# Three relational graph convolutions, two graph convolutions, four graph-attention layers

A Trainium2 kernel in raw Bass, and a series of changes to it. Each change is traced through the code, then its result is given.

The kernel counts edges into adjacency blocks with one-hot matmuls, runs three relational and two plain graph convolutions over 625 nodes in five blocks of 125, and then four attention layers, Q0 to Q3. In an attention layer PE writes GEMM blocks into PSUM, ACT copies them to SBUF, and DVE reduces them to per-head scores. Per head, PE broadcasts a score row (`max_row`), DVE takes the masked maximum (`largest`, `columns`), PE broadcasts two shifted rows (`rows_of`), and ACT copies these (`read_rows`) and exponentiates them (`exps`). DVE forms the probabilities (`tops`, `probs`) and PE sums the weighted features (`sum_block`). Each engine runs its own program, and counting semaphores that rise across all layers order them, with `head0` and `P0` as the offsets of a layer.

## The inputs

The reference program's inputs, by name, type and shape:

~~~text
x: float32 [625, 768]
src: int32 [10000]
dst: int32 [10000]
edge_type_4: int32 [10000]
L0_gnn_W1: float32 [4, 768, 768]
L0_gnn_root1: float32 [768, 768]
L0_gnn_b1: float32 [768]
L0_gnn_W2: float32 [4, 768, 768]
L0_gnn_root2: float32 [768, 768]
L0_gnn_b2: float32 [768]
L0_gnn_W3: float32 [4, 768, 768]
L0_gnn_root3: float32 [768, 768]
L0_gnn_b3: float32 [768]
L1_gnn_W1: float32 [768, 768]
L1_gnn_b1: float32 [768]
L1_gnn_W2: float32 [768, 768]
L1_gnn_b2: float32 [768]
L2_gnn_W1: float32 [768, 1024]
L2_gnn_a_src1: float32 [4, 256]
L2_gnn_a_dst1: float32 [4, 256]
L2_gnn_b1: float32 [1024]
L2_gnn_g1: float32 [1024]
L2_gnn_be1: float32 [1024]
L2_gnn_Wr1: float32 [768, 1024]
L2_gnn_br1: float32 [1024]
L2_gnn_W2: float32 [1024, 768]
L2_gnn_a_src2: float32 [1, 768]
L2_gnn_a_dst2: float32 [1, 768]
L2_gnn_b2: float32 [768]
L2_gnn_g2: float32 [768]
L2_gnn_be2: float32 [768]
L2_gnn_Wr2: float32 [1024, 768]
L2_gnn_br2: float32 [768]
L3_gnn_W1: float32 [768, 768]
L3_gnn_a_src1: float32 [8, 96]
L3_gnn_a_dst1: float32 [8, 96]
L3_gnn_b1: float32 [768]
L3_gnn_W2: float32 [768, 768]
L3_gnn_a_src2: float32 [1, 768]
L3_gnn_a_dst2: float32 [1, 768]
L3_gnn_b2: float32 [768]
~~~

## The kernel

This version passes the check below. Parts that the changes do not touch are left out, as marked.

~~~python
from contextlib import ExitStack
import concourse.bass as bass
from concourse import mybir
F32 = mybir.dt.float32
F32R = mybir.dt.float32r
BF16 = mybir.dt.bfloat16
FP16 = mybir.dt.float16
I32 = mybir.dt.int32
I16 = mybir.dt.int16
ALU = mybir.AluOpType
ACT = mybir.ActivationFunctionType
N = 625
D = 768
E = 10000
BP = 125
NB = N // BP
KC = D // 128
HW = 384
NREL = 4
RLAYERS = 3
PAIR_BASE = 4096
ET = E // BP
SWEEP = 27
CHUNKS = -(-ET // SWEEP)
ETP = SWEEP * CHUNKS
HID = 1024
HEADS2, C2 = 4, 256
HEADS3, C3 = 8, 96
WRING = 10
OH_RING = 3
RAW = 5
NEG = -1.0e30
LN_EPS = 1e-5
SLOPE = 0.2
L0_CHUNKS = 2 * KC * (NREL + 1)
PIECES1 = [(0, 384), (384, 384), (768, 256)]
PIECES = [(0, 384), (384, 384)]
K8 = HID // 128
def gemm_chunks(k, pieces):
    return k * len(pieces)
BASE_L1 = RLAYERS * L0_CHUNKS
BASE_L2 = BASE_L1 + 2 * gemm_chunks(KC, PIECES)
BASE_L2B = BASE_L2 + 2 * gemm_chunks(KC, PIECES1)
BASE_L3 = BASE_L2B + 2 * gemm_chunks(K8, PIECES)
NCHUNKS = BASE_L3 + 2 * gemm_chunks(KC, PIECES)
READ_ROWS = {(3, 0): 0, (4, 0): 1, (2, 1): 0}
ACT_SPLITS = (BASE_L2 + WRING - 1) // WRING * WRING
AHEAD = WRING - 1
class Attention:
    def __init__(self, before, heads, c, k, pieces, residual, chunk, loops):
        g = before
        self.index = g.index + 1 if g else 0
        self.heads, self.c, self.k, self.pieces, self.residual, self.chunk = heads, c, k, pieces, residual, chunk
        self.loops = loops
        self.w = c + 1
        if heads == 1:
            self.groups = [[(0, HW, HW + 1, 0)], [(0, 0, HW, 0)]]
        else:
            n = 512 // self.w
            n = max(i for i in range(1, n + 1) if heads % i == 0)
            self.groups = [[(h, h * self.w, self.w, (h - h0) * self.w) for h in range(h0, h0 + n)]
                           for h0 in range(0, heads, n)]
        self.per_group = len(self.groups[0])
        self.ring = 3 if self.index == 0 else 5
        self.gemm0 = g.gemm0 + len(g.banks) if g else 0
        self.head0 = g.head0 + g.heads if g else 0
        self.group0 = g.group0 + len(g.groups) if g else 0
        self.used0 = g.used0 + (g.heads * NB - len(g.groups) if g.heads > 1 else 0) if g else 0
        n = len(pieces)
        self.banks = [b % 8 for b in range(NB * n)] + (list(range(NB)) * n if residual else [])
        self.end = chunk + (2 if residual else 1) * n * k
        self.max_at = {0: {15: 0, 22: 1}, 1: {11: 0}, 2: {3: 0}}.get(self.index, {})
        self.rows_at = {0: {19: 0, 26: 1}, 1: {17: 0}, 2: {5: 0}}.get(self.index, {})
        self.first = min(heads, 2)
        self.half = heads // 2 if self.index == 2 else heads
    def rows_col(self, h):
        return 2 * 512 if self.index == 2 and h == 0 else 5 * 512
    def free_count(self, i):
        last = [j for j in range(i) if self.banks[j] == self.banks[i]]
        return self.gemm0 + last[-1] + 1 if last else 0
    def used_count(self, h, k):
        return self.used0 + h * NB + k + 1 - h // self.per_group
Q0 = Attention(None, HEADS2, C2, KC, PIECES1, True, BASE_L2, True)
Q1 = Attention(Q0, 1, D, K8, PIECES, True, BASE_L2B, True)
Q2 = Attention(Q1, HEADS3, C3, KC, PIECES, False, BASE_L3, False)
Q3 = Attention(Q2, 1, D, KC, PIECES, False, BASE_L3 + 2 * KC, False)
class Memory:
    def __init__(self, nc):
        base = (nc.sbuf_base + 63) // 64 * 64
        def at(name, shape, dt, offset):
            return nc.alloc_sbuf_tensor_at(name, shape, dt, offset=base + offset)
# ... lines 92 to 119 left out
        self.sweep = at("sweep_sums", [128, 2, NB, N], I32, ah)
        self.odd = at("sweep_odd", [128, 2, N], I32, ah + 25024)
        self.oh_src = at("onehot_src", [128, OH_RING, N], BF16, ah + 30080)
        self.oh_dst = at("onehot_dst", [128, OH_RING, N], BF16, ah + 35136)
        self.iota = at("iota", [128, N], FP16, ah + 40192)
        edges = ah + 41472
        self.edges_i = at("edges_int", [128, 3, ET], I32, edges)
        self.src_f = at("src_f", [128, ETP], F32, edges + 960)
        self.dst_f = at("dst_f", [128, ETP], F32, edges + 1312)
        self.typ_f = at("typ_f", [128, ETP], F32, edges + 1664)
        self.val_f = at("val_f", [128, ETP], F32, edges + 2016)
        self.tmp_f = at("tmp_f", [128, ETP], F32, edges + 2368)
        self.dstp_f = at("dst_of_pair", [128, 2, ETP], F32, edges + 2720)
        self.inv = [at(f"inv_degree{r}", [128, N], F32, ah + 39520 + 2528 * r) for r in range(NREL - 1)]
        self.inv.append(at("inv_degree3", [128, N], F32, tail))
        self.stats = at("ln_stats", [128, NB, 2, 6], F32, small)
        self.mv = at("ln_mean_var", [128, NB, 2], F32, small + 256)
        self.std = at("ln_std", [128, NB], F32, small + 320)
        self.dinv = at("gcn_dinv", [128, NB], F32, small + 384)
        self.deg = at("gcn_deg", [128, NB], F32, small + 448)
        self.xres = at("x_residual", [128, NB, D], F32, ah)
        self.ch = at("gcn_counts_hi", [128, NB, N], F32R, ah + 15360)
        self.cl = at("gcn_counts_lo", [128, NB, N], F32R, ah + 27904)
        self.cf = at("gcn_counts", [128, NB, N], F32, ah + 56416)
        self.bias1 = at("gcn_bias", [128, 2, D], F32, bias)
        self.diag = at("mask_diagonal", [128, BP], F32, ah + 68928)
        self.feat = at("features", [128, 1028 * NB], F32, ah + 15360)
        self.resid = at("residual_product", [128, NB, HID], F32, ah + 35936)
        self.prob = at("probs", [128, 5, N], F32, ah + 56416)
# ... lines 149 to 152 left out
        self.cnt_loop = at("counts_loops", [128, NB, N], I16, bias)
        self.par = [at("par0", [128, HID], F32, h), at("par1", [128, HID], F32, tail),
                    at("par2", [128, HID], F32, ah + 56416 + 7520), at("par3", [128, HID], F32, x + 40000)]
        self.par0b = at("par0b", [128, D], F32, h + 3072)
        self.xh8 = at("x8T_hi", [128, K8, N], F32R, x)
        self.xl8 = at("x8T_lo", [128, K8, N], F32R, x + 20000)
        cols = small + 512
        (self.al_src, self.al_dst, self.al_src2, self.al_max, self.row1, self.row2, self.al_sum) = (
            at(n, [128, NB, HEADS3], F32, cols + 160 * i) for i, n in enumerate(
                ("al_src", "al_dst", "al_src_slope", "al_max", "row_steep", "row_flat", "al_sum")))
        self.z = at("z", [128, NB, 4], F32, cols + 160 * 7)
        self.shift = at("ln_shift", [128, NB], F32, cols + 160 * 7 + 96)
        self.flat = [at("flat0", [128, 2, N], F32, x + 30016), at("flat1", [128, 2, N], F32, ah + 30912)]
        self.max_scratch = at("max_scratch", [128, N], F32, bias + 6272)
def program(nc, x, src, dst, etype, weights, rgcn_bias, gcn_bias, vec, out):
    ctx = ExitStack()
    with ctx:
        nc.disable_value_cache = True
        mem = Memory(nc)
        ps = ctx.enter_context(nc.psum_tensor("psum", [128, 8 * 512], F32))
        def sem(name):
            return ctx.enter_context(nc.semaphore(name))
        consts_ready = sem("consts_ready")
# ... lines 176 to 221 left out
        UNITS = 2 * NB
        T_L1 = UNITS * (1 + RLAYERS)
        H_LAYER = 2 * NREL * NB
        H_L1 = RLAYERS * H_LAYER
        TAIL = N - 512
        SWEEP_BANKS = [(5, 512, N), (6, 512, N)] + [(m, 0, 512) for m in range(NB)]
        XRES_AT, BIAS1_AT = 175, 190
        MASK_HALVES = ((0, 3 * BP), (3 * BP, N))
        def bank(b, a=0, e=512, p=BP):
            return ps[0:p, b * 512 + a:b * 512 + e]
        def rows(t, m, a, e):
            return t[0:BP, m, a:e]
        def nodes(m):
            return slice(m * BP, (m + 1) * BP)
        def unit(k, m, i):
            return [(c, m) for c in range(i * (k // 2), (i + 1) * (k // 2))]
        def unit_out(t, u):
            return t[:, u[0][0]:u[-1][0] + 1, nodes(u[0][1])]
        def unit_in(b, u):
            return ps[:, b * 512:b * 512 + len(u) * BP].rearrange("p (c n) -> p c n", c=len(u))
        def unit_bank(m, i):
            return 5 + (2 * m + i) % 3
        block = ctx.enter_context(nc.Block())
        gemm_done = sem("gemm_done")
        gemm_read = sem("gemm_read")
        params_loaded = sem("params_loaded")
        al_ready = sem("al_ready")
        max_row_done = sem("max_row_done")
        max_done = sem("max_done")
        top_ready = sem("top_ready")
        cols_ready = sem("cols_ready")
        rows_done = sem("rows_done")
        rows_read = sem("rows_read")
        exp_done = sem("exp_done")
        prob_ready = sem("prob_ready")
        prob_used = sem("prob_used")
        part_done = sem("part_done")
        part_read = sem("part_read")
        bias_added = sem("bias_added")
# ... lines 261 to 265 left out
        T_Q = [T_L1 + (1 + i) * UNITS for i in range(4)]
        def score_pieces(off):
            for m in range(NB):
                a, e = off + m * BP, off + (m + 1) * BP
                cut = -(-(a + 1) // 512) * 512
                for p, q in ((a, min(e, cut)), (cut, e)):
                    if q > p:
                        yield m, p, q, p - a, q - a
        def feat(q, m, h0=0, h1=None):
            v = mem.feat[0:BP, 0:NB * q.heads * q.w].rearrange("p (m h w) -> p m h w", m=NB, h=q.heads)
            return v[:, m, h0:q.heads if h1 is None else h1, 0:q.c]
        def feat_flat(q, m, a, e):
            v = mem.feat[0:BP, 0:NB * q.heads * q.w].rearrange("p (m n) -> p m n", m=NB)
            return v[:, m, a:e]
# ... lines 280 to 287 left out
        def blocks_at(step):
            t = [0, 1] if step == 0 else [step + 1] if step + 1 < (NREL - 1) * NB else []
            return [(1 + i // NB, i % NB) for i in t]
        def in_steps(*stages):
            for step in range(NB + max(lag for _, lag in stages)):
                for stage, lag in stages:
                    if 0 <= step - lag < NB:
                        stage(step - lag)
        @block.sync
        def _(sp):
# ... lines 298 to 300 left out
            sp.dma_start(mem.bias0[0:BP, :, :].rearrange("p l d -> p (l d)"),
                         rgcn_bias.rearrange("(a l) d -> a (l d)", a=1).to_broadcast([BP, RLAYERS * D])
                         ).then_inc(bias_loaded, 16)
            def load(c, slot, first=False):
                if not first:
                    sp.wait_ge(w_lo_ready, c - RAW + 1)
                sp.dma_start(mem.raw[:, slot, :], weights[bass.ds(c, 1), :, :].rearrange("a p n -> p (a n)")
                             ).then_inc(raw_loaded[slot], 16)
            for c in range(RAW):
                load(c, c, first=True)
            with sp.Fori(1, XRES_AT // RAW) as i:
                for slot in range(RAW):
                    load(i * RAW + slot, slot)
            sp.wait_ge(agg_used, (2 * RLAYERS - 1) * (NREL * NB - 1) + 2 * NB)
            sp.dma_start(mem.xres[0:BP, :, :], x.rearrange("(m p) d -> p m d", p=BP)).then_inc(res_loaded, 16)
            with sp.Fori(XRES_AT // RAW, BIAS1_AT // RAW) as i:
# ... lines 317 to 328 left out
            for m in range(NB):
                sp.wait_ge(normed[5], m + 1)
                sp.dma_start(o[:, m, :], mem.xres[0:BP, m, :]).then_inc(stored, 16)
            sp.wait_ge(stored, 16 * NB)
        @block.gpsimd
        def _(pool):
# ... lines 335 to 342 left out
            for r in (2, 3, 0, 1):
                nc.gpsimd.memset(mem.cnt[:, r, :, :], 0.0).then_inc(zeroed, 1)
            def split(c, slot, raw_slot, turn, first=False):
                if not first:
                    pool.wait_ge(w_used, c - WRING + 1)
# ... lines 348 to 355 left out
            def split_loop(c0, c1):
                with pool.Fori(c0 // WRING, c1 // WRING) as i:
                    for j in range(WRING):
                        split(i * WRING + j, j, j % RAW, i * (WRING // RAW) + j // RAW + 1)
            def split_lo(c0, c1):
                for c in range(c0, c1):
                    pool.wait_ge(w_hi_ready, c + 1)
                    nc.gpsimd.tensor_tensor(mem.wl[:, c % WRING, :], mem.raw[:, c % RAW, :],
                                            mem.wh[:, c % WRING, :].bitcast(F32), ALU.subtract).then_inc(w_lo_ready, 1)
# ... lines 365 to 386 left out
        def _(act):
# ... lines 388 to 393 left out
            def read_sweep(done, free, s):
                for j, (b, a, e) in enumerate(SWEEP_BANKS):
# ... lines 396 to 402 left out
                    else:
                        o, i = mem.sweep[0:BP, s, b, 0:512], bank(b)
                    nc.scalar.activation(o, i, ACT.Copy).then_inc(sweep_read, 1)
            def h_hi(i, slot, scale=None):
                act.wait_ge(h_done, i + 1)
                if scale is None:
# ... lines 409 to 419 left out
            act.wait_ge(decoded, CHUNKS * 40 + 20 + 1)
            nc.scalar.activation(mem.ctot[0:BP, :, :], mem.cnt[0:BP, 0, :, :], ACT.Copy).then_inc(ctot_begun, 1)
            def adjacency_hi(r, m):
                act.wait_ge(adj_scaled, r * NB + m + 1)
                nc.scalar.activation(mem.ah[0:BP, r, m, :], mem.cnt[0:BP, r, m, :], ACT.Copy).then_inc(adj_hi_ready, 1)
            for m in range(NB):
                adjacency_hi(0, m)
# ... lines 427 to 441 left out
            def std(n):
                def stage(m):
                    act.wait_ge(var_ready[n], m + 1)
                    t = mem.std[0:BP, m:m + 1]
                    nc.scalar.activation(t, t, ACT.Sqrt).then_inc(std_ready[n], 1)
                return stage
            def norm(n, source, dest):
                def stage(m):
                    act.wait_ge(shift_ready[n], m + 1)
                    nc.scalar.activation(dest(m), source(m), ACT.Identity, bias=mem.shift[0:BP, m:m + 1],
                                         scale=mem.std[0:BP, m:m + 1]).then_inc(normed[n], 1)
                return stage
            def hi(t, k, dst, func=ACT.Copy):
                return lambda m: turn_hi(t, k, dst, func, m)
            def x_nat(m):
                return mem.xn[0:BP, m, :]
            def x_res(m):
                return mem.xres[0:BP, m, :]
            def gcn_hi(m):
                if m == 0:
                    act.wait_ge(out_read, RLAYERS * 10)
                nc.scalar.activation(mem.ch[0:BP, m, :], mem.cf[0:BP, m, :], ACT.Copy).then_inc(gcn_hi_ready, 1)
            def degree_root(m):
                if m == 0:
                    act.wait_ge(gdeg_ready, 1)
                    nc.scalar.activation(mem.deg[0:BP, :], mem.deg[0:BP, :], ACT.Sqrt).then_inc(gsqrt_ready, 1)
# ... lines 468 to 470 left out
            for layer in range(2):
                for i in range(2 * NB):
                    h_hi(H_L1 + layer * 2 * NB + i, i % 2, mem.dinv[0:BP, i % NB:i % NB + 1])
                if layer == 0:
                    for m in range(NB):
                        turn_hi(T_L1, KC, mem.xh, ACT.Relu, m)
            def load_row(name, row, width):
                act.dma_start(row[0:BP, 0:width],
                              vec[name].rearrange("(a n) -> a n", a=1).to_broadcast([BP, width])
                              ).then_inc(params_loaded, 16)
            chunks_split = [ACT_SPLITS]
            def split_hi(end):
                for c in range(chunks_split[0], min(end, NCHUNKS)):
                    act.wait_ge(raw_loaded[c % RAW], 16 * (c // RAW + 1))
                    act.wait_ge(w_used, c - WRING + 1)
                    nc.scalar.activation(mem.wh[:, c % WRING, :], mem.raw[:, c % RAW, :], ACT.Copy
                                         ).then_inc(w_hi_ready, 1)
                chunks_split[0] = max(chunks_split[0], min(end, NCHUNKS))
            def attention(q, later):
                n = len(q.pieces)
                flat = mem.flat[0 if q.index == 0 else 1]
                def read_rows(h):
                    act.wait_ge(rows_done, q.head0 + h + 1)
                    if h >= 2:
                        act.wait_ge(exp_done, 2 * (q.head0 + h - 1) * NB)
                    a = q.rows_col(h)
                    nc.scalar.activation(mem.rows[0:BP, h % 2, :], ps[0:BP, a:a + 2 * N], ACT.Copy
                                         ).then_inc(rows_read, 1)
                def exps(j):
                    h, k = j // NB, j % NB
                    if k == 0:
                        act.wait_ge(rows_read, q.head0 + h + 1)
                        act.wait_ge(cols_ready, q.head0 + h + 1)
                    if j >= 3:
                        act.wait_ge(prob_ready, q.head0 * NB + j - 2)
                    nc.scalar.activation(mem.score[0:BP, j % 3, :], mem.rows[0:BP, h % 2, 0:N], ACT.Exp,
                                         bias=mem.al_src[0:BP, k, h:h + 1]).then_inc(exp_done, 1)
                    if j >= 2:
                        act.wait_ge(top_ready, q.head0 * NB + j - 1)
                    nc.scalar.activation(flat[0:BP, j % 2, :], mem.rows[0:BP, h % 2, N:2 * N], ACT.Exp,
                                         bias=mem.al_src2[0:BP, k, h:h + 1]).then_inc(exp_done, 1)
                for g, bank_ in enumerate(q.banks):
# ... lines 513 to 527 left out
                    ins.then_inc(gemm_read, 1)
                    if m == NB - 1 and piece == n:
                        act.wait_ge(al_ready, (q.head0 + q.heads) * 2 * NB)
                        for args in later:
                            load_row(*args)
                    if m == NB - 1 and (piece, q.index) in READ_ROWS:
                        read_rows(READ_ROWS[piece, q.index])
                    if q.residual and g == len(q.banks) - NB - 1:
                        for j in range(3):
                            exps(j)
                if not q.residual:
                    read_rows(0)
                for j in range(3 if q.residual else 0, q.heads * NB):
                    h, k = j // NB, j % NB
                    split_hi(min(chunks_split[0] + 2, q.end + AHEAD))
                    exps(j)
                    if k == 3 and h + 1 < q.heads and h + 1 not in q.rows_at.values():
                        read_rows(h + 1)
                split_hi(q.end + AHEAD)
            par = mem.par
            act.wait_ge(out_done, RLAYERS * 10 + 4 * NB)
            for args in (("L2_gnn_a_src1", par[0], HID), ("L2_gnn_a_dst1", par[1], HID)):
                load_row(*args)
            in_steps((std(1), 0), (norm(1, x_nat, x_res), 1), (hi(T_Q[0], KC, mem.xh), 2))
            act.wait_ge(counts_kept, 1)
            for args in (("L2_gnn_be1", par[2], HID), ("L2_gnn_br1", par[3], HID)):
# ... lines 554 to 563 left out
            def q1_out(m):
                return feat_flat(Q1, m, 0, D)
# ... lines 566 to 570 left out
            def elu_exp(m):
                act.wait_ge(part_read, (Q2.group0 + 1) * NB + m + 1)
                nc.scalar.activation(mem.feat[0:BP, m * D:(m + 1) * D], mem.resid[0:BP, m, 0:D], ACT.Exp
                                     ).then_inc(elu_out, 1)
# ... lines 575 to 580 left out
        def _(dve):
            steps = [0]
            def link(ins):
                steps[0] += 1
                ins.then_inc(vchain, 1)
                dve.wait_ge(vchain, steps[0])
# ... lines 587 to 632 left out
            with dve.Fori(0, CHUNKS) as c:
                for p in range(2):
                    for t in range(SWEEP):
                        n, slot = p * SWEEP + t, (p * SWEEP + t) % OH_RING
                        dve.wait_ge(onehot_used, c * (2 * SWEEP) + max(n - OH_RING + 2, 0) + 1)
                        col = bass.ds(c * SWEEP + t, 1)
                        nc.vector.tensor_scalar(mem.oh_src[0:BP, slot, :], mem.iota[0:BP, :], mem.src_f[0:BP, col],
                                                mem.val_f[0:BP, col], ALU.is_equal, ALU.mult)
                        nc.vector.tensor_scalar(mem.oh_dst[0:BP, slot, :], mem.iota[0:BP, :], mem.dstp_f[0:BP, p, col],
                                                None, ALU.is_equal).then_inc(onehot_ready, 1)
                        if 2 <= t < 22:
                            if t == 2:
                                dve.wait_ge(zeroed, 2 * p + 2)
                                dve.wait_ge(sweep_read, c * 14 + 7 * p + 1)
                            decode(1 - p, t - 2, c * 40 + (20 * p + t - 2))
            dve.wait_ge(sweep_read, CHUNKS * 14 + 1)
            for k in range(20):
                decode(1, k, CHUNKS * 40 + k)
            def row3(ap):
                return ap.unsqueeze(1).to_broadcast([BP, NB, N])
            dve.wait_ge(decoded, CHUNKS * 40 + 20 + 1)
            for r in range(NREL):
                dve.wait_ge(degree_done, r + 1)
                nc.vector.tensor_scalar(mem.inv[r][0:BP, :], ps[0:BP, r * 1024:r * 1024 + N], 1.0, None, ALU.max
                                        ).then_inc(inv_ready, 1)
            dve.wait_ge(inv_ready, NREL)
            def inverse(r, a=0, e=N):
                inv = mem.inv[r][0:BP, a:e]
                link(nc.vector.reciprocal(inv, inv))
            def scale(r, m):
                c = mem.cnt[0:BP, r, m, :]
                if r:
                    link(nc.vector.tensor_tensor(mem.ctot[0:BP, m, :], mem.ctot[0:BP, m, :], c, ALU.add))
                nc.vector.tensor_tensor(c, c, mem.inv[r][0:BP, :], ALU.mult).then_inc(adj_scaled, 1)
            def adjacency_lo(r, m):
                dve.wait_ge(adj_hi_ready, r * NB + m + 1)
                nc.vector.tensor_tensor(mem.al[0:BP, r, m, :], mem.cnt[0:BP, r, m, :],
                                        mem.ah[0:BP, r, m, :].bitcast(F32), ALU.subtract).then_inc(adj_lo_ready, 1)
            inverse(0)
            dve.wait_ge(ctot_begun, 1)
            for m in range(NB):
                scale(0, m)
            inverse(1)
            for m in range(NB):
                adjacency_lo(0, m)
            inverse(2)
            def h_lo(i, slot, scale=None):
                dve.wait_ge(h_hi_ready, i + 1)
                o, p, h = mem.hl[0:BP, slot, :], bank(5 + slot, 0, HW), mem.hh[0:BP, slot, :].bitcast(F32)
                if scale is None:
                    nc.vector.tensor_tensor(o, p, h, ALU.subtract).then_inc(h_lo_ready, 1)
                else:
                    nc.vector.scalar_tensor_tensor(o, p, scale, h, ALU.mult, ALU.subtract).then_inc(h_lo_ready, 1)
            def x_nat(m, a=0, e=D):
                return mem.xn[0:BP, m, a:e]
            def x_res(m, a=0, e=D):
                return mem.xres[0:BP, m, a:e]
            def stat(m, f, source):
                return nc.vector.bn_stats(mem.stats[0:BP, m, f, :], source)
            def var(n, m):
                link(nc.vector.bn_aggr(mem.mv[0:BP, m, :], mem.stats[0:BP, m, :, :]))
                nc.vector.tensor_scalar(mem.std[0:BP, m:m + 1], mem.mv[0:BP, m, 1:2], LN_EPS, None, ALU.add
                                        ).then_inc(var_ready[n], 1)
            def shift(n):
                def stage(m):
# ... lines 698 to 700 left out
                    nc.vector.scalar_tensor_tensor(mem.shift[0:BP, m:m + 1], mem.mv[0:BP, m, 0:1], -1.0, t,
                                                   ALU.mult, ALU.mult).then_inc(shift_ready[n], 1)
                return stage
            def lo(t, k=KC, relu=False):
                dst = (mem.xh, mem.xl) if k == KC else (mem.xh8, mem.xl8)
                return lambda m: turn_lo(t, k, *dst, relu, m)
            def res_first_half(m, bias_row):
                link(nc.vector.tensor_tensor(x_nat(m, 0, HW), x_nat(m, 0, HW), x_res(m, 0, HW), ALU.add))
                stat(m, 0, x_nat(m, 0, HW))
                link(nc.vector.tensor_tensor(x_res(m, HW), x_res(m, HW), bias_row, ALU.add))
# ... lines 711 to 718 left out
            def second_half(l):
                for i in range(H_LAYER // 2, H_LAYER):
                    h_lo(l * H_LAYER + i, i % 2)
                in_steps((rgcn_sums(l, 1), 0), (lo(l * UNITS + UNITS, relu=True), 2))
# ... lines 723 to 764 left out
            def degrees(m):
                if m == 0:
                    dve.wait_ge(gdeg_done, 1)
                    nc.vector.tensor_copy(mem.deg[0:BP, :], bank(7, 0, NB)).then_inc(gdeg_ready, 1)
            def inverse_root(m):
                if m == 0:
                    dve.wait_ge(gsqrt_ready, 1)
                    nc.vector.reciprocal(mem.dinv[0:BP, :], mem.deg[0:BP, :]).then_inc(dinv_ready, 1)
            def gcn_lo(m):
                dve.wait_ge(gcn_hi_ready, m + 1)
                nc.vector.tensor_tensor(mem.cl[0:BP, m, :], mem.cf[0:BP, m, :], mem.ch[0:BP, m, :].bitcast(F32),
                                        ALU.subtract).then_inc(gcn_lo_ready, 1)
# ... lines 777 to 795 left out
            def gcn_sums(layer, f, m, plus):
                n = RLAYERS * 10 + (layer * 2 + f) * NB + m + 1
                dve.wait_ge(out_done, n)
                nc.vector.scalar_tensor_tensor(x_nat(m, f * HW, (f + 1) * HW), bank(m, 0, HW), mem.dinv[0:BP, m:m + 1],
                                               plus, ALU.mult, ALU.add).then_inc(out_read, 1)
                return n
            for layer in range(2):
# ... lines 803 to 827 left out
            def attention(q, bias, src_row, dst_row, dest, first, all_rows, tail):
# ... lines 829 to 833 left out
                link(nc.vector.memset(v[:, :, q.c:q.w], 1.0))
                dve.wait_ge(params_loaded, 16 * first)
                scratch = mem.prob[0:BP, 0:3, :].rearrange("p a n -> p (a n)")
                def head_scores(h):
                    last_piece = next(i for i, (a, w) in enumerate(q.pieces) if (h + 1) * q.c <= a + w)
                    for m in range(NB):
                        dve.wait_ge(gemm_read, q.gemm0 + last_piece * NB + m + 1)
                        for j, row, o in ((0, src_row, mem.al_src), (1, dst_row, mem.al_dst)):
                            done = 2 * ((q.head0 + h) * NB + m) + j
                            if 2 * (h * NB + m) + j >= 2:
                                dve.wait_ge(al_ready, done - 1)
                            nc.vector.tensor_tensor_reduce(
                                out=scratch[:, done % 2 * D:done % 2 * D + q.c],
                                in0=feat_flat(q, m, h * q.w, h * q.w + q.c),
                                in1=row[0:BP, h * q.c:(h + 1) * q.c], scale=1.0, scalar=0.0, op0=ALU.mult,
                                op1=ALU.add, accum_out=o[0:BP, m, h:h + 1]).then_inc(al_ready, 1)
                    dve.wait_ge(al_ready, (q.head0 + h + 1) * 2 * NB)
                    link(nc.vector.tensor_scalar(mem.al_src2[0:BP, :, h], mem.al_src[0:BP, :, h], SLOPE, None,
                                                 ALU.mult))
                def largest(h, m):
                    if m == 0:
                        dve.wait_ge(max_row_done, q.head0 + h + 1)
                    done = (q.head0 + h) * NB + m
                    if h or m:
                        dve.wait_ge(max_done, done)
                    nc.vector.tensor_tensor_reduce(
                        out=mem.max_scratch[0:BP, :], in0=ps[0:BP, q.rows_col(h):q.rows_col(h) + N], in1=mask[0:BP, m, :], scale=1.0,
                        scalar=-3.0e38, op0=ALU.add, op1=ALU.max, accum_out=mem.al_max[0:BP, m, h:h + 1]
                    ).then_inc(max_done, 1)
                def columns(h):
                    dve.wait_ge(max_done, (q.head0 + h + 1) * NB)
                    u, m_, d = mem.al_sum[0:BP, :, h], mem.al_max[0:BP, :, h], mem.al_dst[0:BP, :, h]
                    link(nc.vector.tensor_tensor(u, m_, d, ALU.add))
                    link(nc.vector.scalar_tensor_tensor(m_, u, SLOPE, u, ALU.mult, ALU.max))
                    nc.vector.tensor_tensor(mem.row1[0:BP, :, h], d, m_, ALU.subtract)
                    nc.vector.scalar_tensor_tensor(mem.row2[0:BP, :, h], d, SLOPE, m_, ALU.mult, ALU.subtract
                                                   ).then_inc(cols_ready, 1)
                def probs(j):
                    dve.wait_ge(top_ready, P0 + j + 1)
                    if j >= q.ring:
                        h, k = (j - q.ring) // NB, (j - q.ring) % NB
                        if k == NB - 1 and (h + 1) % q.per_group == 0:
                            dve.wait_ge(part_done, (q.group0 + h // q.per_group + 1) * NB)
                        else:
                            dve.wait_ge(prob_used, q.used_count(h, k))
                    nc.vector.scalar_tensor_tensor(mem.prob[0:BP, j % q.ring, :], mem.score[0:BP, j % 3, :], 1.0,
                                                   cnt[0:BP, j % NB, :], ALU.min, ALU.mult).then_inc(prob_ready, 1)
                def tops(j):
                    dve.wait_ge(exp_done, 2 * (P0 + j + 1))
                    t = mem.score[0:BP, j % 3, :]
                    nc.vector.scalar_tensor_tensor(t, t, 1.0, flat[0:BP, j % 2, :], ALU.min, ALU.max
                                                   ).then_inc(top_ready, 1)
# ... lines 886 to 893 left out
                def read_group(i, m):
                    for j, (h, a, width, off) in enumerate(q.groups[i]):
                        if a + width == (h + 1) * q.w:
                            width -= 1
                        b0 = a - h * (q.w - q.c)
                        ins = nc.vector.scalar_tensor_tensor(dest(m, a, b0, width), bank(m, off, off + width),
                                                             mem.z[0:BP, m, j:j + 1], bias(m, b0, width),
                                                             ALU.mult, ALU.add)
                    ins.then_inc(part_read, 1)
# ... lines 903 to 913 left out
                for j in range(q.heads * NB):
                    h, k = j // NB, j % NB
                    if j + 1 < q.heads * NB and k < NB - 1:
                        tops(j + 1)
                    if k == 1 and h and h % q.per_group == 0:
                        inverse_sums(h // q.per_group - 1)
                        for m in range(NB):
                            read_group(h // q.per_group - 1, m)
                    probs(j)
                    if q.first <= h + 2 < q.heads:
                        if k in (3, 4):
                            for m in ((0, 1, 2), (3, 4))[k - 3]:
                                largest(h + 2, m)
                        if k == 4:
                            columns(h + 2)
                    if j + 1 < q.heads * NB and k == NB - 1:
                        tops(j + 1)
                for i in range(q.heads // q.per_group - 1, len(q.groups)):
                    inverse_sums(i)
                    if i < len(q.groups) - 1:
                        for m in range(NB):
                            read_group(i, m)
                last = len(q.groups) - 1
                def out(m):
                    read_group(last, m)
                    dve.wait_ge(part_read, (q.group0 + last) * NB + m + 1)
                in_steps((out, 0), *tail)
            def in_place(q):
                return lambda m, a, b0, width: feat_flat(q, m, a, a + width)
            def row_of(t):
                return lambda m, b0, width: t[0:BP, b0:b0 + width]
            def by_heads(row):
                return row[0:BP, 0:HID].rearrange("p (h c) -> p h c", h=HEADS2)
            def q0_stats(m):
                stat(m, 0, feat(Q0, m, 0, 2))
                link(stat(m, 1, feat(Q0, m, 2, 4)))
                var(2, m)
# ... lines 951 to 961 left out
                def stage(m):
                    stat(m, 0, feat_flat(Q1, m, 0, HW))
                    link(stat(m, 1, feat_flat(Q1, m, HW, D)))
                    var(n, m)
# ... lines 966 to 976 left out
            def elu(m):
                dve.wait_ge(elu_out, m + 1)
                e, t = mem.feat[0:BP, m * D:(m + 1) * D], mem.resid[0:BP, m, 0:D]
                link(nc.vector.tensor_scalar(e, e, 1.0, -1.0, ALU.min, ALU.add))
                nc.vector.scalar_tensor_tensor(t, t, 0.0, e, ALU.max, ALU.add).then_inc(layer_ready, 1)
            attention(Q2, row_of(mem.par[1]), mem.par[0], mem.par0b,
                      lambda m, a, b0, width: mem.resid[0:BP, m, b0:b0 + width], 15, 15,
                      [(elu, 1), (lo(T_Q[3]), 3)])
            def last_bias(m, b0, width):
                dve.wait_ge(res_biased, m + 1)
                return x_res(m, b0, b0 + width)
            def last_stats(m):
                stat(m, 0, x_nat(m, 0, HW))
                link(stat(m, 1, x_nat(m, HW)))
                var(5, m)
# ... lines 992 to 995 left out
        def _(pe):
            def of(t):
                return lambda m, c: t[0:BP, m, c * 128:(c + 1) * 128]
# ... lines 999 to 1007 left out
            def gemm_block(o, xh, xl, m, k, c, static, width, stop, owed=False):
# ... lines 1009 to 1020 left out
                return ins
            def aggregate(adj_h, adj_l, s, slot, i, start, stop, after_gemm, free=None):
                pe.wait_ge(h_lo_ready, i + 1)
                for m in range(NB):
# ... lines 1025 to 1069 left out
            for m in range(NB):
                pe.wait_ge(decoded, CHUNKS * 40 + 4 * (m + 1) + 1)
                for r in range(NREL):
# ... lines 1073 to 1075 left out
                    if m == NB - 1:
                        ins.then_inc(degree_done, 1)
            pe.wait_ge(inv_ready, NREL)
            def root(l, f, m):
                static = f * (L0_CHUNKS // 2)
                ins = gemm_block(bank(m, 0, HW), mem.xh, mem.xl, m, KC, l * L0_CHUNKS + static, static, HW, False)
                if m == NB - 1:
                    ins.then_inc(w_used, 1)
# ... lines 1084 to 1114 left out
                def turn_out(m):
                    pe.wait_ge(out_read, l * 10 + (NB + m + 1))
                    turn(KC, of(mem.xn), l * UNITS + UNITS, m)
                def next_root(m):
                    pe.wait_ge(xT_lo_ready, l * UNITS + (UNITS + 2 * (m + 1)))
                    root(l + 1, 0, m)
                in_steps((turn_out, 0), (next_root, 2))
            relational(RLAYERS - 1)
            def turn_normed(n, u0):
                def stage(m):
                    pe.wait_ge(normed[n], m + 1)
                    turn(KC, of(mem.xres), u0, m)
                return stage
# ... lines 1128 to 1166 left out
            def attention(q, xh, xl, u0, turn_block):
                n = len(q.pieces)
                owed = [False]
                def first_piece(m):
                    pe.wait_ge(xT_lo_ready, u0 + 2 * (m + 1))
                    gemm_block(bank(q.banks[m], 0, q.pieces[0][1]), xh, xl, m, q.k, q.chunk, q.chunk,
                               q.pieces[0][1], True).then_inc(gemm_done, 1)
                def chunk_step(piece, j):
# ... lines 1175 to 1193 left out
                    if j == q.k - 1:
                        owed[0] = True
                def broadcast_row(t, h, off):
                    for m, p, e, a, z in score_pieces(off):
                        ins = nc.tensor.matmul(ps[0:BP, p:e], t[0:BP, m, h:h + 1].to_broadcast([BP, BP]),
                                               mem.ident[0:BP, a:z], start=True, stop=True)
                        if owed[0] and m == 0:
                            ins.then_inc(w_used, 1)
                            owed[0] = False
                    return ins
                def max_row(h):
                    pe.wait_ge(al_ready, (q.head0 + h + 1) * 2 * NB)
                    if h:
                        pe.wait_ge(rows_read, q.head0 + h)
                    elif q.index == 2:
                        pe.wait_ge(gemm_read, q.gemm0 + NB)
                    else:
                        pe.wait_ge(gemm_read, q.gemm0 + NB * n)
                    if h == 1:
                        pe.wait_ge(gemm_read, q.gemm0 + NB * n)
                    broadcast_row(mem.al_src, h, q.rows_col(h)).then_inc(max_row_done, 1)
                def rows_of(h):
                    pe.wait_ge(cols_ready, q.head0 + h + 1)
                    broadcast_row(mem.row1, h, q.rows_col(h))
                    broadcast_row(mem.row2, h, q.rows_col(h) + N).then_inc(rows_done, 1)
                in_steps((turn_block, 0), (first_piece, 2))
                owed[0] = True
                for step in range((len(q.banks) // NB - 1) * q.k):
                    if step in q.max_at:
                        max_row(q.max_at[step])
                    if step in q.rows_at:
                        rows_of(q.rows_at[step])
                    chunk_step(1 + step // q.k, step % q.k)
                for h in range(q.first):
                    if h not in q.max_at.values():
                        max_row(h)
                    if h == 0 and h not in q.rows_at.values():
                        rows_of(h)
                pe.wait_ge(gemm_read, q.gemm0 + len(q.banks))
                def sum_block(group, h, a, width, off, k, used):
                    j = h * NB + k
                    last = k == NB - 1 and (h, a, width, off) == q.groups[group][-1]
                    for m in range(NB):
                        if k == 0 and off == 0 and group:
                            pe.wait_ge(part_read, (q.group0 + group - 1) * NB + m + 1)
                        ins = nc.tensor.matmul(bank(m, off, off + width), mem.prob[0:BP, j % q.ring, nodes(m)],
                                               feat_flat(q, k, a, a + width), start=(k == 0 and off == 0),
                                               stop=(k == NB - 1), skip_group_check=True)
                        if owed[0]:
                            ins.then_inc(w_used, 1)
                            owed[0] = False
                        elif last:
                            ins.then_inc(part_done, 1)
                    if used and not last:
                        ins.then_inc(prob_used, 1)
                for h in range(q.heads):
                    group = h // q.per_group
                    if h + 1 < q.heads and h + 1 not in q.rows_at.values():
                        rows_of(h + 1)
                    for k in range(NB):
                        if k == 3 and q.first <= h + 2 < q.heads:
                            max_row(h + 2)
                        pe.wait_ge(prob_ready, (q.head0 + h) * NB + k + 1)
                        sum_block(group, *q.groups[group][h % q.per_group], k, q.heads > 1)
                if q.heads == 1:
                    for k in range(NB):
                        sum_block(1, *q.groups[1][0], k, False)
            attention(Q0, mem.xh, mem.xl, T_Q[0], turn_normed(1, T_Q[0]))
            def turn_q0(m):
                pe.wait_ge(layer_ready, m + 1)
                turn(K8, lambda m, c: feat_flat(Q0, m, c // 2 * Q0.w + c % 2 * 128,
                                                c // 2 * Q0.w + c % 2 * 128 + 128), T_Q[1], m)
            attention(Q1, mem.xh8, mem.xl8, T_Q[1], turn_q0)
            attention(Q2, mem.xh, mem.xl, T_Q[2], turn_normed(4, T_Q[2]))
            def turn_q2(m):
                pe.wait_ge(layer_ready, NB + m + 1)
                turn(KC, of(mem.resid), T_Q[3], m)
# ... lines 1271 to 1298 left out
VECTORS = ["L2_gnn_a_src1", "L2_gnn_a_dst1", "L2_gnn_b1", "L2_gnn_g1", "L2_gnn_be1", "L2_gnn_br1",
           "L2_gnn_a_src2", "L2_gnn_a_dst2", "L2_gnn_b2", "L2_gnn_g2", "L2_gnn_be2", "L2_gnn_br2",
           "L3_gnn_a_src1", "L3_gnn_a_dst1", "L3_gnn_b1", "L3_gnn_a_src2", "L3_gnn_a_dst2", "L3_gnn_b2"]
def kernel(**inputs):
# ... lines 1303 to 1316 left out
    aps = [nc.dram_tensor(name, a.shape, mybir.dt.from_np(a.dtype), kind="ExternalInput").ap()
           for name, a in arrays.items()]
    out = nc.dram_tensor("out_dram", (N, D), F32, kind="ExternalOutput").ap()
# ... lines 1320 to 1323 left out
~~~

## The check

Each version is built for the chip and then run in the instruction-level simulator with its race detector on. The run must end, and the outputs must be finite and agree with the reference within bounds. A version can fail by a data race (a PSUM bank conflict among them), a semaphore race, a deadlock, NaN or inf, wrong values, a read of memory that it has not written, or a refusal by the build. The simulator fills memory that was never written with NaN and refuses most reads of bytes that still belong to an earlier tile.

## Change 1, to the kernel above

This one passes the check and is taken as given; some later changes start from it.

~~~diff
--- before.py
+++ after.py
@@ -43,6 +43,7 @@
 BASE_L2B = BASE_L2 + 2 * gemm_chunks(KC, PIECES1)
 BASE_L3 = BASE_L2B + 2 * gemm_chunks(K8, PIECES)
 NCHUNKS = BASE_L3 + 2 * gemm_chunks(KC, PIECES)
+KR, KL = 3, 1
 READ_ROWS = {(3, 0): 0, (4, 0): 1, (2, 1): 0}
 ACT_SPLITS = (BASE_L2 + WRING - 1) // WRING * WRING
 AHEAD = WRING - 1
@@ -72,9 +73,12 @@
         self.max_at = {0: {15: 0, 22: 1}, 1: {11: 0}, 2: {3: 0}}.get(self.index, {})
         self.rows_at = {0: {19: 0, 26: 1}, 1: {17: 0}, 2: {5: 0}}.get(self.index, {})
         self.first = min(heads, 2)
+        self.stored = self.index == 2
         self.half = heads // 2 if self.index == 2 else heads
     def rows_col(self, h):
         return 2 * 512 if self.index == 2 and h == 0 else 5 * 512
+    def max_count(self, h):
+        return (self.head0 + h + 1) - (HEADS3 - 2 if self.index == 3 else 0)
     def free_count(self, i):
         last = [j for j in range(i) if self.banks[j] == self.banks[i]]
         return self.gemm0 + last[-1] + 1 if last else 0
@@ -163,6 +167,7 @@
         self.z = at("z", [128, NB, 4], F32, cols + 160 * 7)
         self.shift = at("ln_shift", [128, NB], F32, cols + 160 * 7 + 96)
         self.flat = [at("flat0", [128, 2, N], F32, x + 30016), at("flat1", [128, 2, N], F32, ah + 30912)]
+        self.al_rows = at("al_rows", [128, HEADS3 - 2, N], F32, x + 30016)
         self.max_scratch = at("max_scratch", [128, N], F32, bias + 6272)
 def program(nc, x, src, dst, etype, weights, rgcn_bias, gcn_bias, vec, out):
     ctx = ExitStack()
@@ -248,6 +253,8 @@
         al_ready = sem("al_ready")
         max_row_done = sem("max_row_done")
         max_done = sem("max_done")
+        al_row_done = sem("al_row_done")
+        al_row_stored = sem("al_row_stored")
         top_ready = sem("top_ready")
         cols_ready = sem("cols_ready")
         rows_done = sem("rows_done")
@@ -537,11 +544,19 @@
                             exps(j)
                 if not q.residual:
                     read_rows(0)
-                for j in range(3 if q.residual else 0, q.heads * NB):
+                if q.stored:
+                    exps(0)
+                    exps(1)
+                    for h in range(q.first, q.heads):
+                        act.wait_ge(al_row_done, h - q.first + 1)
+                        a = h % 2 * 1024
+                        nc.scalar.activation(mem.al_rows[0:BP, h - q.first, :], ps[0:BP, a:a + N], ACT.Copy
+                                             ).then_inc(al_row_stored, 1)
+                for j in range(3 if q.residual else 2 if q.stored else 0, q.heads * NB):
                     h, k = j // NB, j % NB
                     split_hi(min(chunks_split[0] + 2, q.end + AHEAD))
                     exps(j)
-                    if k == 3 and h + 1 < q.heads and h + 1 not in q.rows_at.values():
+                    if k == (KR if q.stored else 3) and h + 1 < q.heads and h + 1 not in q.rows_at.values():
                         read_rows(h + 1)
                 split_hi(q.end + AHEAD)
             par = mem.par
@@ -851,13 +866,18 @@
                     link(nc.vector.tensor_scalar(mem.al_src2[0:BP, :, h], mem.al_src[0:BP, :, h], SLOPE, None,
                                                  ALU.mult))
                 def largest(h, m):
-                    if m == 0:
-                        dve.wait_ge(max_row_done, q.head0 + h + 1)
+                    if q.stored and h >= q.first:
+                        row = mem.al_rows[0:BP, h - q.first, :]
+                        dve.wait_ge(al_row_stored, h - q.first + 1)
+                    else:
+                        row = ps[0:BP, q.rows_col(h):q.rows_col(h) + N]
+                        if m == 0:
+                            dve.wait_ge(max_row_done, q.max_count(h))
                     done = (q.head0 + h) * NB + m
                     if h or m:
                         dve.wait_ge(max_done, done)
                     nc.vector.tensor_tensor_reduce(
-                        out=mem.max_scratch[0:BP, :], in0=ps[0:BP, q.rows_col(h):q.rows_col(h) + N], in1=mask[0:BP, m, :], scale=1.0,
+                        out=mem.max_scratch[0:BP, :], in0=row, in1=mask[0:BP, m, :], scale=1.0,
                         scalar=-3.0e38, op0=ALU.add, op1=ALU.max, accum_out=mem.al_max[0:BP, m, h:h + 1]
                     ).then_inc(max_done, 1)
                 def columns(h):
@@ -1213,6 +1233,8 @@
                         pe.wait_ge(gemm_read, q.gemm0 + NB * n)
                     broadcast_row(mem.al_src, h, q.rows_col(h)).then_inc(max_row_done, 1)
                 def rows_of(h):
+                    if q.stored and h:
+                        pe.wait_ge(rows_read, q.head0 + h)
                     pe.wait_ge(cols_ready, q.head0 + h + 1)
                     broadcast_row(mem.row1, h, q.rows_col(h))
                     broadcast_row(mem.row2, h, q.rows_col(h) + N).then_inc(rows_done, 1)
@@ -1230,6 +1252,14 @@
                     if h == 0 and h not in q.rows_at.values():
                         rows_of(h)
                 pe.wait_ge(gemm_read, q.gemm0 + len(q.banks))
+                if q.stored:
+                    pe.wait_ge(rows_read, q.head0 + 1)
+                    for h in range(q.first, q.heads):
+                        pe.wait_ge(al_ready, (q.head0 + h + 1) * 2 * NB)
+                        if h >= q.first + 2:
+                            pe.wait_ge(al_row_stored, h - q.first - 1)
+                        broadcast_row(mem.al_src, h, h % 2 * 1024).then_inc(al_row_done, 1)
+                    pe.wait_ge(al_row_stored, q.heads - q.first)
                 def sum_block(group, h, a, width, off, k, used):
                     j = h * NB + k
                     last = k == NB - 1 and (h, a, width, off) == q.groups[group][-1]
@@ -1248,11 +1278,14 @@
                         ins.then_inc(prob_used, 1)
                 for h in range(q.heads):
                     group = h // q.per_group
-                    if h + 1 < q.heads and h + 1 not in q.rows_at.values():
+                    if h + 1 < q.heads and h + 1 not in q.rows_at.values() and (h == 0 or not q.stored):
                         rows_of(h + 1)
                     for k in range(NB):
                         if k == 3 and q.first <= h + 2 < q.heads:
-                            max_row(h + 2)
+                            if q.stored:
+                                rows_of(h + 2)
+                            else:
+                                max_row(h + 2)
                         pe.wait_ge(prob_ready, (q.head0 + h) * NB + k + 1)
                         sum_block(group, *q.groups[group][h % q.per_group], k, q.heads > 1)
                 if q.heads == 1:
~~~

## Change 2, on top of change 1

~~~diff
--- before.py
+++ after.py
@@ -43,7 +43,7 @@
 BASE_L2B = BASE_L2 + 2 * gemm_chunks(KC, PIECES1)
 BASE_L3 = BASE_L2B + 2 * gemm_chunks(K8, PIECES)
 NCHUNKS = BASE_L3 + 2 * gemm_chunks(KC, PIECES)
-KR, KL = 3, 1
+KR, KL = 1, 0
 READ_ROWS = {(3, 0): 0, (4, 0): 1, (2, 1): 0}
 ACT_SPLITS = (BASE_L2 + WRING - 1) // WRING * WRING
 AHEAD = WRING - 1
@@ -941,10 +941,11 @@
                             read_group(h // q.per_group - 1, m)
                     probs(j)
                     if q.first <= h + 2 < q.heads:
-                        if k in (3, 4):
-                            for m in ((0, 1, 2), (3, 4))[k - 3]:
+                        k0 = KL if q.stored else 3
+                        if k in (k0, k0 + 1):
+                            for m in ((0, 1, 2), (3, 4))[k - k0]:
                                 largest(h + 2, m)
-                        if k == 4:
+                        if k == k0 + 1:
                             columns(h + 2)
                     if j + 1 < q.heads * NB and k == NB - 1:
                         tops(j + 1)
~~~

In Q2 the change moves ACT's `read_rows(h + 1)` from `k` of 3 to 1, and DVE's `largest` and `columns` for head `h + 2` from `k` of 3 and 4 to 0 and 1. Two things are to be checked: whether each row of `al_rows` is stored before `largest` reads it, and whether `read_rows` runs exactly once for each head of Q2, before that head's `exps`.

DVE's earliest read of `al_rows` is `largest(2, 0)` at `j` of 0, behind a wait for `al_row_stored` of 1; head h waits for h - 1. ACT raises that semaphore six times right after `exps(1)`, waiting only for `al_row_done`. PE's broadcasts need `gemm_read`, `al_ready`, a `rows_read` of 6 and, from head 4 on, earlier copies, none of which depends on these reads. Each row is stored before it is read.

`read_rows(h + 1)` stands in ACT's loop under `k == (KR if q.stored else 3)`, now `k` of 1. For Q2 that loop begins at `j` of 2, since `exps(0)` and `exps(1)` are issued ahead of the copies. Head 0 has `k` of 1 only at `j` of 1, so `read_rows(1)` is never issued.

Q0, Q1 and `read_rows(0)` leave `rows_read` at 6. After `exps(4)`, ACT's `exps(5)` waits for 5 + 1 + 1 = 7. The next increment, `read_rows(2)`, follows `exps(6)` in ACT's own stream. PE's `rows_of(2)` waits for the same 7, and DVE's `tops(5)` waits for `exp_done` of 62 where 60 have come. Nothing moves again.

Verdict: it deadlocks.

Result: the version deadlocked.

~~~text
DeadlockException: Deadlock detected!
simulate(): machine quiescent with 15 timeline(s) still parked — deadlock:
  Core 0: ACT waits for an instruction of its own.
  The program has branches, so an instruction said to be still to come may never run.
  Core 0: ACT is stuck at I-2086 (EventSemaphore, just before kernel.py:513): rows_read (Sem182) is 6 and must be >= 7. ACT I-2096 (Activation, kernel.py:504) would add 1,
~~~

## Change 3, to the kernel above

~~~diff
--- before.py
+++ after.py
@@ -130,8 +130,7 @@
         self.val_f = at("val_f", [128, ETP], F32, edges + 2016)
         self.tmp_f = at("tmp_f", [128, ETP], F32, edges + 2368)
         self.dstp_f = at("dst_of_pair", [128, 2, ETP], F32, edges + 2720)
-        self.inv = [at(f"inv_degree{r}", [128, N], F32, ah + 39520 + 2528 * r) for r in range(NREL - 1)]
-        self.inv.append(at("inv_degree3", [128, N], F32, tail))
+        self.inv = at("inv_degree", [128, NREL, N], F32, ah + 37504 + 2016)
         self.stats = at("ln_stats", [128, NB, 2, 6], F32, small)
         self.mv = at("ln_mean_var", [128, NB, 2], F32, small + 256)
         self.std = at("ln_std", [128, NB], F32, small + 320)
@@ -653,17 +652,17 @@
             dve.wait_ge(decoded, CHUNKS * 40 + 20 + 1)
             for r in range(NREL):
                 dve.wait_ge(degree_done, r + 1)
-                nc.vector.tensor_scalar(mem.inv[r][0:BP, :], ps[0:BP, r * 1024:r * 1024 + N], 1.0, None, ALU.max
+                nc.vector.tensor_scalar(mem.inv[0:BP, r, :], ps[0:BP, r * 1024:r * 1024 + N], 1.0, None, ALU.max
                                         ).then_inc(inv_ready, 1)
             dve.wait_ge(inv_ready, NREL)
             def inverse(r, a=0, e=N):
-                inv = mem.inv[r][0:BP, a:e]
+                inv = mem.inv[0:BP, r, a:e]
                 link(nc.vector.reciprocal(inv, inv))
             def scale(r, m):
                 c = mem.cnt[0:BP, r, m, :]
                 if r:
                     link(nc.vector.tensor_tensor(mem.ctot[0:BP, m, :], mem.ctot[0:BP, m, :], c, ALU.add))
-                nc.vector.tensor_tensor(c, c, mem.inv[r][0:BP, :], ALU.mult).then_inc(adj_scaled, 1)
+                nc.vector.tensor_tensor(c, c, mem.inv[0:BP, r, :], ALU.mult).then_inc(adj_scaled, 1)
             def adjacency_lo(r, m):
                 dve.wait_ge(adj_hi_ready, r * NB + m + 1)
                 nc.vector.tensor_tensor(mem.al[0:BP, r, m, :], mem.cnt[0:BP, r, m, :],
~~~

The change replaces the four separate `inv` tensors, the last of which lay at `tail`, by one tensor of `NREL` contiguous rows at `ah + 39520`. Two things are to be checked: whether `iota` and the edge buffers have had their last read before `mem.inv` is written over them, and whether each row of `mem.inv` stays intact until its last `scale` while `adjacency_hi` fills `mem.ah`.

`iota` at `ah + 40192` and the edge buffers up to `ah + 44840` lie under rows 0 to 2 of `mem.inv`, `ah + 39520` to `ah + 47020`. Their printed readers are DVE's one-hot `tensor_scalar` instructions. After that loop DVE waits for `sweep_read` of 43, `decoded` of 141 and `degree_done` before it writes `mem.inv`, so those reads are over.

Taking `mem.ah`, whose own line is left out, to start at `ah`, its row (r, m) begins at (5r + m) * 2500. Rows (3, 0) to (3, 2) end at `ah + 45000`, over rows 0 to 2 of `mem.inv`, whose last scale is the 15th and is awaited by then. Row 3 of `mem.inv` spans `ah + 47020` to `ah + 49520`. Row (3, 3) spans `ah + 45000` to `ah + 47500`, so it covers the first 120 values of row 3.

`adjacency_hi(3, 3)` waits for `adj_scaled` of 19, which `scale(3, 3)` gives. `scale(3, 4)` is the 20th and still reads all of row 3; no printed line holds ACT back for it, and `blocks_at` lists (3, 4) one step later. DVE then reads `mem.inv` bytes that hold `mem.ah`, a read the simulator refuses and a wrong factor on the chip.

Verdict: it reads memory that it has not written, or goes out of bounds.

Result: the version read memory that it had not written, or went out of bounds.

~~~text
RuntimeError: Attempt to read data for sbuf tensor inv_degree_76 (id: 33) accessed memory that's potentially conflicting with
  - adj_hi_57 (line 91, 
~~~

## Change 4, on top of change 1

~~~diff
--- before.py
+++ after.py
@@ -868,7 +868,6 @@
                 def largest(h, m):
                     if q.stored and h >= q.first:
                         row = mem.al_rows[0:BP, h - q.first, :]
-                        dve.wait_ge(al_row_stored, h - q.first + 1)
                     else:
                         row = ps[0:BP, q.rows_col(h):q.rows_col(h) + N]
                         if m == 0:
@@ -941,10 +940,11 @@
                             read_group(h // q.per_group - 1, m)
                     probs(j)
                     if q.first <= h + 2 < q.heads:
-                        if k in (3, 4):
-                            for m in ((0, 1, 2), (3, 4))[k - 3]:
+                        k0 = KL if q.stored else 3
+                        if k in (k0, k0 + 1):
+                            for m in ((0, 1, 2), (3, 4))[k - k0]:
                                 largest(h + 2, m)
-                        if k == 4:
+                        if k == k0 + 1:
                             columns(h + 2)
                     if j + 1 < q.heads * NB and k == NB - 1:
                         tops(j + 1)
~~~

The change removes DVE's wait on `al_row_stored` in `largest` and, in Q2, runs `largest` and `columns` for head `h + 2` at `k` of 1 and 2 in place of 3 and 4. Two things are to be checked: whether the remaining waits order ACT's copies into `al_rows` before `largest` reads them, and whether the waits on `max_done`, `cols_ready` and `prob_ready` can all be met in the new order.

ACT issues `exps(0)` and `exps(1)`, then its six copies into `al_rows`, then `exps(2)`. Q2 begins with `exp_done` at 50, so the two instructions of `exps(2)` bring it to 56. The first `largest` on `al_rows` is `largest(2, 0)` at `j` of 1, after `probs(1)`. In that same pass DVE has run `tops(2)`, which waits for `exp_done` of 2 * (25 + 3) = 56. The Trainium skill's page "PSUM — Partial Sum Buffer" states that ScalarE's queue is strict FIFO, so that count covers all six copies. Every later `largest` follows on DVE.

`largest` waits on `max_done` only for the increments of the `largest` calls before it, and `columns(h + 2)` waits for those of its own head; DVE makes all of them. `cols_ready` thus rises at `k` of 2, ahead of PE's `rows_of(h + 2)` at `k` of 3.

That call also needs `read_rows(h + 1)`, which follows `exps(5h + 3)`. Those exps need `prob_ready` only through `probs(5h)`. `probs` in head h wait for sums of head h - 1, which PE has issued before it enters head h. No wait turns back on itself.

Verdict: it passes the check.

Result: the version passed the check.

## Change 5, on top of change 4

~~~diff
--- before.py
+++ after.py
@@ -866,17 +866,13 @@
                     link(nc.vector.tensor_scalar(mem.al_src2[0:BP, :, h], mem.al_src[0:BP, :, h], SLOPE, None,
                                                  ALU.mult))
                 def largest(h, m):
-                    if q.stored and h >= q.first:
-                        row = mem.al_rows[0:BP, h - q.first, :]
-                    else:
-                        row = ps[0:BP, q.rows_col(h):q.rows_col(h) + N]
-                        if m == 0:
-                            dve.wait_ge(max_row_done, q.max_count(h))
+                    if m == 0:
+                        dve.wait_ge(max_row_done, q.head0 + h + 1)
                     done = (q.head0 + h) * NB + m
                     if h or m:
                         dve.wait_ge(max_done, done)
                     nc.vector.tensor_tensor_reduce(
-                        out=mem.max_scratch[0:BP, :], in0=row, in1=mask[0:BP, m, :], scale=1.0,
+                        out=mem.max_scratch[0:BP, :], in0=ps[0:BP, q.rows_col(h):q.rows_col(h) + N], in1=mask[0:BP, m, :], scale=1.0,
                         scalar=-3.0e38, op0=ALU.add, op1=ALU.max, accum_out=mem.al_max[0:BP, m, h:h + 1]
                     ).then_inc(max_done, 1)
                 def columns(h):
~~~

The change makes `largest` read its row from PSUM at `q.rows_col(h)` for every head, after a wait for `max_row_done` to reach `q.head0 + h + 1`, in place of `al_rows` and `max_count`. Two things are to be checked: whether PE raises `max_row_done` to each count awaited in Q2 and Q3, and whether those PSUM columns hold head `h`'s `al_src` row whenever `largest` reads them.

In the version it starts from, `max_row` in Q2 runs for heads 0 and 1 only; the head loop calls `rows_of(h + 2)`, and the early broadcasts raise `al_row_done`. Q0 gives four increments of `max_row_done`, Q1 one and Q2 two, so the count rests at 7. `largest(2, 0)` now waits for 5 + 2 + 1 = 8. Q3 would await 14 while its single `max_row` could make only 8, but Q2 comes first.

For heads 2 to 7 `q.rows_col(h)` is column 2560. Their `al_src` rows were broadcast to columns 0 and 1024, while `rows_of` puts `row1` and `row2` from 2560 on. The columns hold the wrong row, a second fault, hidden because the wait ahead of the read never passes.

At `j` of 1 DVE finishes `tops(2)` and `probs(1)`, so `prob_ready` is 27, and stops in `largest(2, 0)`. PE stops before `sum_block` at `k` of 2, which needs `prob_ready` of 28. ACT runs through `exps(4)` and stops in `exps(5)`, which needs 28 too. The 28th increment is `probs(2)`, behind the stalled `largest`, and PE has no `max_row` left in Q2.

Verdict: it deadlocks.

Result: the version deadlocked.

~~~text
DeadlockException: Deadlock detected!
simulate(): machine quiescent with 41 timeline(s) still parked — deadlock:
  core 0 I-14349: parked on DeviceAcquire { device: Engine { engine: PE, component: WAIT_STAGE }, role: OTHER, parts: DeviceParts { mask: 65535, mode: 0 } }
  core 0 I-14349: parked on SemWait { wait: SyncWait { sync_type: semaphore, id: 184, ant_name: Some("prob_ready"), wait_mode: sem_ge_imm, wait_value: Some(28), wait_reg: None }, receive_overhead_ns: 29 }
  core 0 I-14350: parked on DeviceAcquire { device: Engine { engine: PE, component: WAIT_STAGE }, role: OTHER, parts: DeviceParts { mask: 65535, mode: 0 } }
  core 0 I-14351: parked on DeviceAcquire { device: Engine { engine: PE, component: WAIT_STAGE }, role: OTHER, parts: DeviceParts { mask: 65535, mode: 0 } }
[cut]
~~~
